# A change to a kernel

A Trainium2 kernel in Tile. Each change is traced through the code before it is run; then its result is given, and at the end why.

## The inputs

From the reference program:

~~~python
kernel_name = 'mk_gnn_resnorm_d1_gnn_r8_82d4e1'
~~~

The reference program's inputs, by name, type and shape:

~~~text
x: float32 [12500, 128]
src: int32 [200000]
dst: int32 [200000]
edge_attr_42: float32 [200000, 42]
edge_weight: float32 [200000]
node_vec: float32 [12500]
L0_gnn_w_rel1: float32 [10, 128, 128]
L0_gnn_root1: float32 [128, 128]
L0_gnn_b1: float32 [128]
L0_gnn_w_rel2: float32 [10, 128, 128]
L0_gnn_root2: float32 [128, 128]
L0_gnn_b2: float32 [128]
~~~

## The kernel

This version passes the check below. Parts that the changes do not touch are left out, as marked.

~~~python
from contextlib import ExitStack
import concourse.bass as bass
import concourse.tile as tile
from concourse import bass_isa, mybir
from concourse.bass import ds
from concourse.masks import make_identity
from concourse._compat import with_exitstack
F32 = mybir.dt.float32
BF16 = mybir.dt.bfloat16
I32 = mybir.dt.int32
AF = mybir.ActivationFunctionType
ALU = mybir.AluOpType
AX = mybir.AxisListType
PSUM = bass.MemoryType.PSUM
DRAM = bass.MemoryType.DRAM
DVE = mybir.EngineType.DVE
SP = mybir.EngineType.SP
P = 128
NREL = 10
EMB = 16
RS = 32
# ... lines 22 to 27 stand in the diff
OB = 7
GQ = 8
GB2 = 8
AHEAD = 1
BEHIND = 2
LAND = 2
DB = 8
Q = 32
L = 40
CT = 128
YB = 512
RN = 2 * YB
RT = 11
REACH = 560
SIGMAS = 4.25
BN = 2 * P
KSEEN = (3, 43)
KGAP = 44
HB = 4
SPLIT = 64
LEAD = 40
LAST = 40
READY = 5
NEAR = 4
GAPW = 112
LOW = 1 << 13
TOPN = (1 << 14) - 1
OFF = 80
EDGE = 2 * OFF + WN
RW = RN + EDGE
W = 128
GT = 125
EPS = 1e-5
FAR = 1 << 20
@with_exitstack
def rgcn_resnorm_kernel(ctx: ExitStack, tc: tile.TileContext, x, src, dst, attr, w_rel1, root1, b1,
                        w_rel2, root2, b2, out):
    nc = tc.nc
    N, C = x.shape
    E = src.shape[0]
    D = attr.shape[1]
    CE = CT * P
    NT = -(-E // P)
    NCH = -(-NT // CT)
    parts = [(t, min(QB, NT - t)) for t in range(0, NT, QB)]
    NPT = len(parts)
    CP = CT // QB
    NPAD = N + W
    starts = list(range(0, N - YB - 2 * P, BN))
# ... lines 77 to 96 left out
    def finished_in(k):
        return -(-done_after(k) // QB) - 1 + BEHIND
    K0, K1 = KSEEN
    seen_from = {k: QB * (finished_in(k) + READY) for k in range(K0, K1 + 1)}
    NR = min(P - 1, 1 + (NT - seen_from[K0]) // RT)
    T0 = NT - RT * NR
    NX = T0 + RT
    ER = RT * P
# ... lines 105 to 107 left out
        return starts[max((k for k in seen_from if seen_from[k] <= t), default=K0) + 1] if t >= NX else starts[KGAP + 1]
    dense = [1 - limit_of(t) / N for t in range(T0, NT)]
    mean = [sum(P * d for d in dense[r * RT:(r + 1) * RT]) for r in range(NR)]
    var = [sum(P * d * (1 - d) for d in dense[r * RT:(r + 1) * RT]) for r in range(NR)]
    cap_of = [min(ER, int(m + SIGMAS * v ** 0.5) + 1) for m, v in zip(mean, var)]
    def extents(a, b, base):
        to, at = [], base
        for r in range(a, b):
            m, d = sum(mean[a:r]), (SIGMAS ** 2 * sum(var[a:r])) ** 0.5
            e, g = sum(mean[a:r + 1]), (SIGMAS ** 2 * sum(var[a:r + 1])) ** 0.5
            to.append((max(base, int(base + m - d) - 1), int(base + e + g) + 3))
        return to
    def row_width(r):
        return int(max(11.6 / dense[t] for t in range(r * RT, r * RT + RT)) + 1.99) if r else GAPW
    def rows_at(u, at):
        rs = [r for r, (lo, hi) in at.items() if lo < u * P + P and hi > u * P]
        return (min(rs), max(rs)) if rs else (max(at), max(at))
    def nodes_at(u, at):
        a, b = rows_at(u, at)
        return STEP * (T0 + RT * a) - OFF, min(N - 1, STEP * (T0 + RT * (b + 1)) + OFF + WN)
    sections, slots, extent = [], 0, [{}, {}]
    for l, (a, last) in enumerate(((0, SPLIT), (SPLIT, NR))):
        while a < last:
            b = a + 1
            while b < last:
                at = dict(enumerate(extents(a, b + 1, 0), a))
                ns = [nodes_at(u, at) for u in range(-(-at[b][1] // P))]
                if max(hi - lo for lo, hi in ns) + row_width(b) > REACH:
                    break
                b += 1
            sections.append((a, slots))
            extent[l].update(enumerate(extents(a, b, slots), a))
            slots = extent[l][b - 1][1]
            a = b
        slots = -(-slots // P) * P
        if not l:
            UX = slots // P
    NT2 = slots // P
    def floor_of(t):
        return starts[sum(done_after(k) <= t for k in range(NBLK - 1))]
    def bounds(t):
        return max(0, t * STEP - OFF, floor_of(t)), min(N - 1, t * STEP + OFF)
    def bounds2(u):
        return nodes_at(u, extent[u >= UX])
    def width2(u):
        a, b = rows_at(u, extent[u >= UX])
# ... lines 154 to 159 stand in the diff
    small = ctx.enter_context(tc.tile_pool(name="small", bufs=2))
    ps_f = ctx.enter_context(tc.tile_pool(name="ps_f", bufs=2, space=PSUM))
    hD = dram.tile([N, C], F32, name="hD")
    hT = dram.tile([C, N], F32, name="hT")
    XH = dram.tile([2 * N, 2 * C], F32, name="XH")
    YD = dram.tile([(N + 1) * NREL, C], F32, name="YD")
    by_node = YD.rearrange("(n r) c -> n (r c)", r=NREL)
    SD = dram.tile([C, NREL, N], F32, name="SD")
    KD = dram.tile([1, L + NT * P + L], F32, name="KD")
    CN = dram.tile([1, NT * P], F32, name="CN")
    counts = dram.tile([RS, NPAD], F32, name="counts")
    fast = ctx.enter_context(ExitStack())
    keep = fast.enter_context(tc.tile_pool(name="keep", bufs=1))
    rows_ = fast.enter_context(tc.tile_pool(name="rows", bufs=2))
    lasting = fast.enter_context(tc.tile_pool(name="lasting", bufs=1))
    gathers = [lasting.tile([P, GQ * C], F32, name=f"g{i}") for i in range(GB)]
    hots_ = [lasting.tile([P, YB], F32, name=f"oh{i}") for i in range(OB)]
    staged = [lasting.tile([P, HB * C], F32, name=f"ys{i}") for i in range(2)]
    turn_of_ = {"g": 0, "oh": 0, "ys": 0}
    def next_of(kind, of):
        turn_of_[kind] += 1
        return of[(turn_of_[kind] - 1) % len(of)]
    first_layer = ExitStack()
    ps_z = first_layer.enter_context(tc.tile_pool(name="ps_z", bufs=1, space=PSUM))
    ps_c = first_layer.enter_context(tc.tile_pool(name="ps_c", bufs=1, space=PSUM))
    prep = first_layer.enter_context(tc.tile_pool(name="prep", bufs=1))
    eqp = first_layer.enter_context(tc.tile_pool(name="eqp", bufs=2))
    ident = const.tile([P, P], F32, name="ident")
    make_identity(nc, ident)
    idxE = keep.tile([P, NT], I32, name="idxE")
    keyE = keep.tile([P, NT], F32, name="keyE")
    wE = keep.tile([P, NT], F32, name="wE")
    moved = keep.tile([P, 2 * G], I32, name="moved")
    movedf = keep.tile([P, 2 * G], F32, name="movedf")
    cc = keep.tile([P, 2, NREL, RW], F32, name="cc")
    def chunk_rows(c):
        return min(CT, NT - c * CT)
    def rows_from(to, a, c, left, n):
        p = chunk_rows(c)
        last = c == NCH - 1
        full = p - 1 if last else p
        nc.sync.dma_start(to[:full, :n], bass.AP(a.tensor, a.offset + c * CE - left, [[P, full], [1, n]]))
        if last:
            m = n
            nc.sync.dma_start(to[full:p, :m], bass.AP(a.tensor, a.offset + E - P - left, [[P, 1], [1, m]]))
    behind = mybir.DependencyInfo(mybir.DependencyClass.NoSync, mybir.DependencyReason.SCHED_ONLY)
# ... lines 206 to 215 left out
    def turned(t, c, shift=0):
# ... lines 217 to 219 left out
        pt = ps_f.tile([P, YB], F32, name="pf")
        nc.tensor.transpose(pt[:, :p], t[:p], ident[:p, :p])
        return pt, t0, p
    def to_edges(to, at, c):
        pt, t0, p = at
        return early(c, nc.vector.tensor_copy(to[:, t0:t0 + p], pt[:, :p]))
    def sources_in(c):
        p = chunk_rows(c)
        s_i = prep.tile([P, P], I32, name="s_i")
# ... lines 229 to 243 left out
    pads = const.tile([P, L + 1], I32, name="pads")
# ... lines 245 to 254 left out
    nc.gpsimd.iota(low, pattern=[[0, 1]], base=16 * (STEP * T0 - OFF), channel_multiplier=16 * STEP * RT,
# ... lines 256 to 258 left out
    bank = ps_c.tile([P, YB], F32, name="bank")
    at = [0]
    def in_bank(n):
        at[0] += n
        assert at[0] <= YB
# ... lines 264 to 268 left out
    nc.vector.tensor_copy(identb, ident)
# ... lines 270 to 282 left out
    flag_i = const.tile([1, 1], I32, name="flag_i")
    b_i = keep.tile([NCH, CT], I32, name="b_i")
    b_r = keep.tile([NCH, CT], I32, name="b_r")
# ... lines 286 to 290 left out
    def places():
# ... lines 292 to 303 left out
        early(0, nc.vector.tensor_scalar(lows, lows, float(P), None, op0=ALU.mult))
# ... lines 305 to 313 left out
        lap_of = keep.tile([NCH, CT], I32, name="lap_of")
# ... lines 315 to 321 left out
        nc.vector.tensor_reduce(worst, off, axis=AX.X, op=ALU.max)
        nc.vector.tensor_tensor(fl[:NCH], fl[:NCH], worst, op=ALU.max)
    limit = keep.tile([P, RT], F32, name="limit")
    rooms = keep.tile([P, 2], F32, name="rooms")
    some = keep.tile([P, 1], F32, name="some")
    def more(to, r, by):
        nc.vector.tensor_scalar(some, place, r - 0.5, float(by), op0=ALU.is_gt, op1=ALU.mult)
        nc.vector.tensor_tensor(to, to, some, op=ALU.add)
    def row_limits():
        tiles = keep.tile([P, RT], F32, name="tiles")
        nc.vector.tensor_scalar(some, place, float(RT), float(T0), op0=ALU.mult, op1=ALU.add)
        nc.vector.tensor_scalar(tiles, columns[:, :RT], some, None, op0=ALU.add)
        nc.vector.memset(limit, 0.0)
        yield 1
        for k, t in seen_from.items():
            if k > K0:
                nc.vector.scalar_tensor_tensor(limit, tiles, t - 0.5, limit, op0=ALU.is_gt, op1=ALU.add)
            if k % 4 == 0:
                yield 1
        nc.vector.tensor_scalar(limit, limit, float(BN), float(starts[K0 + 1]), op0=ALU.mult, op1=ALU.add)
        nc.vector.memset(limit[:1], float(limit_of(T0)))
        yield 1
        nc.vector.tensor_scalar(tiles, limit, -P / N, float(P), op0=ALU.mult, op1=ALU.add)
        nc.vector.tensor_reduce(rooms[:, 0:1], tiles, axis=AX.X, op=ALU.add)
        nc.vector.tensor_tensor(tiles, tiles, tiles, op=ALU.mult)
        nc.vector.tensor_reduce(rooms[:, 1:2], tiles, axis=AX.X, op=ALU.add)
        nc.vector.scalar_tensor_tensor(rooms[:, 1:2], rooms[:, 1:2], -1 / P, rooms[:, 0:1], op0=ALU.mult, op1=ALU.add)
        nc.vector.tensor_scalar(rooms[:, 1:2], rooms[:, 1:2], SIGMAS ** 2, None, op0=ALU.mult)
        yield 1
# ... lines 351 to 353 left out
    def by_relation(a, b, limit=None):
        m, f = moved[:, :b - a], movedf[:, :b - a]
        idx, key = idxE[:, a:b], keyE[:, a:b]
        nc.vector.tensor_scalar(f, key, 0.0, float(KW - 1), op0=ALU.max, op1=ALU.min)
        nc.vector.tensor_scalar(m, f, 171.0, None, op0=ALU.mult)
        nc.vector.tensor_scalar(m, m, 11, None, op0=ALU.arith_shift_right)
        nc.vector.scalar_tensor_tensor(key, m, -float(WN), key, op0=ALU.mult, op1=ALU.add)
        nc.vector.scalar_tensor_tensor(m, idx, float(NREL), m, op0=ALU.mult, op1=ALU.add)
# ... lines 362 to 366 left out
    NC2 = -(-NT2 // P)
# ... lines 368 to 370 left out
    def tile_limits():
# ... lines 372 to 374 left out
        low_of = [-(-extent[r >= SPLIT][r][1] // P) for r in range(NR - 1)]
        low_of[SPLIT - 1] = UX
        high_of = [extent[r >= SPLIT][r][0] // P for r in range(1, NR)]
        for to, first in zip(reach_of, (low_of, high_of)):
            nc.vector.memset(to, 0.0)
            for i, t in enumerate(first):
                nc.vector.scalar_tensor_tensor(to, u, t - 0.5, to, op0=ALU.is_gt, op1=ALU.add)
                if i % 8 == 7:
                    yield 1
        nc.vector.memset(first_of, 0.0)
        was = 0
        for r, to in sections[1:]:
            more(first_of, r, to - was)
            was = to
        nc.vector.tensor_scalar(high, low, -1.0, float(16 * TOPN + 15), op0=ALU.mult, op1=ALU.add)
        a, b = reach_of
        nc.vector.tensor_scalar(a, a, -float(STEP * RT), float(TOPN - (STEP * T0 - OFF)), op0=ALU.mult, op1=ALU.add)
        nc.vector.tensor_scalar(b, b, float(STEP * RT), float(STEP * (T0 + RT) + OFF + WN), op0=ALU.mult, op1=ALU.add)
        nc.vector.tensor_scalar(b, b, float(N - 1), -1.0, op0=ALU.min, op1=ALU.mult)
        nc.vector.tensor_scalar(b, b, float(TOPN), None, op0=ALU.add)
        yield 1
    wsb, rsb, bsb = [], [], []
    def weights_in():
        for l, (wr, ro, bi) in enumerate(((w_rel1, root1, b1), (w_rel2, root2, b2))):
            t = const.tile([P, NREL, C], F32, name=f"w{l}")
            later(nc.sync.dma_start(t, wr.rearrange("r d o -> d r o")))
            wsb.append(t)
            t = const.tile([P, C], F32, name=f"root{l}")
            later(nc.sync.dma_start(t, ro))
            rsb.append(t)
            t = const.tile([P, 1], F32, name=f"b{l}")
            later(nc.sync.dma_start(t, bi.rearrange("(c o) -> c o", o=1)))
            bsb.append(t)
    def argmax(c, ty, v, p, n, pool, ri, top):
        early(c, nc.vector.tensor_reduce(top[:p], v, axis=AX.X, op=ALU.max))
        eq = pool.tile([P, n, NREL], F32, name="eq")
        nc.vector.tensor_tensor(eq[:p], v, top[:p, :, None].to_broadcast([p, n, NREL]), op=ALU.is_equal)
        nc.vector.tensor_tensor(eq[:p], eq[:p], ri[:p, None, :].to_broadcast([p, n, NREL]), op=ALU.mult)
        nc.vector.tensor_reduce(top[:p], eq[:p], axis=AX.X, op=ALU.max)
# ... lines 414 to 424 left out
    def types_in(c):
        p = chunk_rows(c)
        last = c == NCH - 1
        d_i = prep.tile([P, P + L + 1], I32, name="d_i")
# ... lines 429 to 436 left out
    def types_part(c, got, q):
# ... lines 438 to 440 left out
        if q + 2 < P // Q:
            got[2].append(attributes_in(c, q + 2))
    def types_out(c, got):
# ... lines 444 to 446 left out
        d_i, ty, _ = got
# ... lines 448 to 456 left out
    def keys_turned(c, got, d_f):
        p = chunk_rows(c)
        key = prep.tile([P, P], F32, name="key")
        nc.vector.tensor_scalar(key[:p], d_f[:p, :P], d_f[:p, 0:1], None, op0=ALU.subtract)
        nc.vector.scalar_tensor_tensor(key[:p], got[1][:p], float(WN), key[:p], op0=ALU.mult, op1=ALU.add)
        return turned(key, c)
    def checked(c, d_f):
# ... lines 464 to 470 left out
        nc.vector.tensor_reduce(f[:p, 0:1], bad[:p], axis=AX.X, op=ALU.max)
        nc.vector.tensor_tensor(f[:p, 1:2], d_f[:p, P - 1:P], d_f[:p, 0:1], op=ALU.subtract)
        nc.vector.tensor_scalar(f[:p, 1:2], f[:p, 1:2], float(WN) - 0.5, None, op0=ALU.is_gt)
        nc.vector.tensor_reduce(f[:p, 0:1], f[:p], axis=AX.X, op=ALU.max)
# ... lines 475 to 479 left out
    def keys_in(c):
# ... lines 481 to 483 left out
        if c == 0:
            ahead.append(d)
# ... lines 486 to 488 left out
    def same(c, kh, d):
# ... lines 490 to 495 left out
        nc.vector.tensor_tensor(eq[:p], kpP[:p, None, :R].to_broadcast([p, DB, R]), fore, op=ALU.is_equal)
        return eq
    def summed_up(c, eq, d, pc):
        p = window_of(c)[1]
        R = P + L
        if d == 1:
            pc = ps_f.tile([P, 4, P], F32, name="pf")
# ... lines 503 to 507 left out
    def weights_turned(c, held):
# ... lines 509 to 512 left out
        nc.vector.tensor_reduce(cn[:p], pc[:p].rearrange("p k e -> p e k"), axis=AX.X, op=ALU.add)
# ... lines 514 to 524 left out
    def prepared(c):
        got = types_in(c)
        s_i = sources_in(c + 1) if c + 1 < NCH else None
        yield 2
# ... lines 529 to 531 left out
        yield 1
        types_part(c, got, 1)
        yield LAND - 1
        if s_i is not None:
            to_edges(idxE, at, c + 1)
        yield 1
        types_part(c, got, 2)
        yield 1
        types_part(c, got, 3)
        yield 1
        d_f = types_out(c, got)
        at = keys_turned(c, got, d_f)
        yield 1
        checked(c, d_f)
        kh = keys_in(c)
        yield LAND - 1
        to_edges(keyE, at, c)
        pc = eq = None
        yield 1
        for d in range(1, L + 1, DB):
            eq = same(c, kh, d)
            yield 1
            pc = summed_up(c, eq, d, pc)
            yield 1
        yield LAND - 1
        held = [pc]
        del pc
        at = weights_turned(c, held)
        yield LAND
# ... lines 561 to 564 left out
    def rows_dma(sb, dr, k, store):
        n0, n, _ = block(k)
        full = n // P
        pairs = []
        if full:
            pairs.append((sb[:, :full], dr[n0:n0 + full * P, :].rearrange("(t p) c -> p t c", p=P)))
        if n % P:
            pairs.append((sb[:n % P, full], dr[n0 + full * P:n0 + n, :]))
        for a, b in pairs:
            nc.sync.dma_start(b, a) if store else nc.sync.dma_start(a, b)
    zero = const.tile([P, YB], F32, name="zero")
# ... lines 576 to 588 left out
    def features_in(k, l, xb):
# ... lines 590 to 595 left out
        pt = ps_f.tile([P, YB], F32, name="pf")
        for t, h in subs:
            nc.tensor.transpose(pt[:, t * P:t * P + h], xb[:h, t, :], ident[:h, :h])
        nc.scalar.activation(fT[:, :n], pt[:, :n], AF.Copy)
        return fT
    def summed(fT, k, l):
        n0, n, subs = block(k)
        po = ps_f.tile([P, YB], F32, name="pf")
        nc.tensor.matmul(po[:, :n], rsb[l], fT[:, :n], start=True, stop=False)
        nc.tensor.matmul(po[:, :n], ident, acc[:, n0:n0 + n], start=False, stop=True)
# ... lines 606 to 612 left out
    def block_rows(a, k, l):
        n0, n, subs = block(k)
        pr = ps_f.tile([P, 4, C], F32, name="pf")
        for t, h in subs:
            nc.tensor.transpose(pr[:h, t, :], a[:, t * P:t * P + h], ident)
# ... lines 618 to 627 left out
    def normed(k, xb, pr, held=None):
# ... lines 629 to 631 left out
        _, n, subs = block(k)
# ... lines 633 to 646 left out
    HELD = "clamped to a node on the chip"
    def cleared(l, k, h):
        n0, n, _ = block(k)
        o = n0 % RN
        H = NREL // 2
        nc.scalar.activation(cc[:, l, h * H:(h + 1) * H, o:o + n], zero[:, None, :n].to_broadcast([P, H, n]), AF.Copy)
    def sums_stored(k):
        n0, n, _ = block(k)
# ... lines 655 to 665 left out
    def projected(k, l, sums, w=None, f=None, po=None):
        n = block(k)[1]
        if po is None:
            po = ps_f.tile([P, YB], F32, name="pf")
# ... lines 670 to 674 left out
    def gathered(g, j, table, idx, n):
        nc.gpsimd.indirect_dma_start(out=g[:, j * C:(j + n) * C], out_offset=None, in_=table,
                                     in_offset=bass.IndirectOffsetOnAxis(ap=idx, axis=0))
    def hots(keys, weights, cols, n, m):
        oh = next_of("oh", hots_)
        for j in range(n):
            nc.vector.tensor_scalar(oh[:, j * m:(j + 1) * m], cols[:, :m], keys[:, j:j + 1], weights[:, j:j + 1],
                                    op0=ALU.is_equal, op1=ALU.mult)
        return oh
    def offsets(row, t0, n, limits, ring=True):
        lims = [limits(t0 + j) for j in range(n)]
        if ring:
            laps = [lap_of_tile(t0 + j) * RN for j in range(n)]
            lims = [(lo - a, hi - a) for (lo, hi), a in zip(lims, laps)]
            assert all(hi + WN <= RW for _, hi in lims)
        vals = nc.values_load_multi_w_load_instructions(
            row, engines=[DVE], min_val=min(a for a, _ in lims), max_val=max(b for _, b in lims),
            skip_runtime_bounds_check_because="clamped to these nodes on the chip")[1]
        return [nc.s_assert_within(v, a, b, skip_runtime_bounds_check_because="clamped to these nodes on the chip")
                for v, (a, b) in zip(vals, lims)]
    def sum_into(ls, zp, at, off, w):
        m = NREL * w
        if ls.stop - ls.start == 2:
            s = cc[:, :, :, ds(off, w)]
            z = zp[:, at:at + 2 * m].rearrange("c (l r n) -> c l r n", r=NREL, n=w)
        else:
            s = cc[:, ls.start, :, ds(off, w)]
            z = zp[:, at:at + m].rearrange("c (r n) -> c r n", n=w)
        nc.vector.tensor_tensor(s, s, z, op=ALU.add)
    class Later:
        def __init__(self):
            self.due = []
        def at(self, t, f):
            self.due.append((t, f))
        def run(self, t):
            while True:
# ... lines 711 to 724 left out
    def table_rows(a):
        n = min(2 * YB, N - a)
        h = n // P * P
        nc.scalar.dma_start(XH[a:a + n, :C], x[a:a + n, :])
        if h:
            nc.scalar.dma_start(XH[a:a + h, C:].rearrange("(t p) c -> p t c", p=P),
                                zero[:, None, :C].to_broadcast([P, h // P, C]))
        if n - h:
            nc.scalar.dma_start(XH[a + h:a + n, C:], zero[:n - h, :C])
    def layer_1():
# ... lines 735 to 738 left out
        def finish(k, t):
# ... lines 740 to 744 left out
            u = QB if t < NT else 0
# ... lines 746 to 752 left out
            def projected_rows(b, h, r):
                kept_rows()
                m = min(HB, NREL - r) * C
                yb = yb_ if u else next_of("zp", fixed)
                nc.tensor.matmul(yb[:h, :m], fin_a[k][:, b * P:b * P + h], wsb[1][:, r:r + m // C, :], start=True, stop=True)
                unkept.append(lambda: projected_kept(yb, b, h, r))
# ... lines 759 to 766 left out
            def rows_out(_):
                a = fin_a[k]
                pr = ps_f.tile([P, 4, C], F32, name="pf")
                n0, n, subs = block(k)
                for i, h in subs:
                    nc.tensor.transpose(pr[:h, i, :], a[:, i * P:i * P + h], ident)
                po.append(pr)
            def rows_kept(_):
# ... lines 775 to 779 left out
            def features_kept(_):
                n0, n, _ = block(k)
# ... lines 782 to 789 left out
            for j, (b, h, r) in enumerate(groups):
                i = 2 + j if k <= K1 else 1 + j
                todo.at(t + i * u, lambda _, b=b, h=h, r=r: projected_rows(b, h, r))
# ... lines 793 to 796 left out
            if both:
                todo.at(t + u, lambda _: sums_stored(k))
# ... lines 799 to 805 left out
            if k + 1 < NBLK - 1:
                def fetch(t):
                    xbs[k + 1] = rows_in(k + 1)
                def turn(t):
                    n0, n, subs = block(k + 1)
                    pt = ps_f.tile([P, YB], F32, name="pf")
                    for i, h in subs:
                        nc.tensor.transpose(pt[:, i * P:i * P + h], xbs[k + 1][:h, i, :], ident[:h, :h])
                    po.append(pt)
# ... lines 815 to 824 left out
        def kept_rows(_=None):
# ... lines 826 to 828 left out
        yb_ = ps_z.tile([P, YB], F32, name="yb")
# ... lines 830 to 832 left out
        for c in range(1, NCH):
            jobs.job(max(0, (c - 1) * CP - 3) * QB, prepared(c), QB)
        jobs.job(80 * QB, tile_limits(), 2 * QB)
        jobs.job(180 * QB, row_limits(), 2 * QB)
        for n, a in enumerate(range(0, N, 2 * YB)):
            jobs.at((1 + n * 5 // 2) * QB, lambda t, a=a: table_rows(a))
        jobs.at(0, lambda t: nc.scalar.dma_start(YD[:NREL], zero[:NREL, :C]))
        cuts = sorted({NX, NT, *(t for t in seen_from.values() if t > NX)})
        for a, b in zip(cuts, cuts[1:]):
            for m in range(a, b, G):
                jobs.at(max(0, a // QB - 14) * QB, lambda t, m=m, e=min(b, m + G): shifted_rows(m, e, limit_of(m)))
        jobs.at(90 * QB, lambda t: by_relation(T0, NX, limit_of(T0)))
        for n, a in enumerate(range(0, T0, 2 * G)):
            jobs.at((92 + 2 * n) * QB, lambda t, a=a: by_relation(a, min(T0, a + 2 * G)))
        for i, a in enumerate(range(0, NREL * RW, YB)):
            def wipe(t, a=a):
                m = min(YB, NREL * RW - a)
                nc.scalar.activation(cc[:, 1].rearrange("p r n -> p (r n)")[:, a:a + m], zero[:, :m], AF.Copy)
            jobs.at((2 + i) * QB, wipe)
        used = {}
        turn_of_["zp"] = 0
        fixed = [ps_z.tile([P, YB], F32, name=f"zp{i}") for i in range(4)]
        for p in range(-AHEAD, NPT + BEHIND):
# ... lines 856 to 860 left out
            t = p * QB
            if p < NPT:
# ... lines 863 to 868 left out
                slot = [p % 2 * QB + j if plain else 2 * (QB - 1 - j if turn else j) for j in range(n)]
# ... lines 870 to 880 left out
            def products(g, oh, slot, a, b):
                n = parts[p][1]
                for j in range(a, min(b, n)):
                    i = parts[p][0] + j
                    if j % 2 == 0:
                        zps[p, j // 2] = next_of("zp", fixed)
                    zp, o = zps[p, j // 2], j % 2 * 2 * KW
                    for l in (0, 1) if i >= NX else (0,):
                        nc.tensor.matmul(zp[:, o + l * KW:o + (l + 1) * KW], g[:, (slot[j] + l) * C:(slot[j] + l + 1) * C],
                                         oh[:, j * KW:(j + 1) * KW], start=True, stop=True)
            def sums(a, b, then=None):
# ... lines 892 to 896 left out
                if not a and t0 % CT == 0:
                    row = rows_.tile([1, CT], I32, name="row")
# ... lines 899 to 902 left out
                for j in range(a, min(b, n)):
                    i = t0 + j
                    if i and lap_of_tile(i) > lap_of_tile(i - 1):
                        ls = ALL if i >= NX else ONE
                        lap_begun(ls)
                        if lap_of_tile(i) * RN < lap:
                            todo.at(t + 3 * QB, lambda _, ls=ls: edge_cleared(ls))
# ... lines 910 to 912 left out
                if b < QB:
# ... lines 914 to 916 left out
                while done < NBLK and t0 + n >= done_after(done):
                    finish(done, t)
                    done += 1
            if p < NPT - 1:
                sums(0, 2)
                products(*made, 0, 2)
                todo.run(t - QB // 2)
                jobs.run(t)
                sums(2, QB)
                products(*made, 2, QB)
            else:
# ... lines 928 to 931 left out
                sums(2, QB, p < NPT and (lambda: products(*made, 2, QB)))
# ... lines 933 to 941 left out
    for a in range(0, NREL * RW, YB):
        m = min(NREL * RW - a, YB)
# ... lines 944 to 961 left out
    comp = fast.enter_context(tc.tile_pool(name="comp", bufs=1))
    home[0] = comp
    ps_y = fast.enter_context(tc.tile_pool(name="ps_y", bufs=1, space=PSUM))
    banks = [ps_y.tile([P, YB], F32, name=f"zy{i}") for i in range(3)]
    turn_of_["zp"] = 0
    masking = ExitStack()
    ps_m = masking.enter_context(tc.tile_pool(name="ps_m", bufs=1, space=PSUM))
    idxB = comp.tile([P, NT2], I32, name="idxB")
    keyB = comp.tile([P, NT2], F32, name="keyB")
    wB = comp.tile([P, NT2], F32, name="wB")
    rowB = comp.tile([1, NT2], I32, name="rowB")
    mask = ps_m.tile([P, 3 * YB], I32, name="go")
# ... lines 974 to 978 left out
    packed = comp.tile([P, -(-NT2 // P), 2 * P], F32, name="packed")
    edge = STEP * (T0 + RT * SPLIT)
    def brought_together(ready, first):
        EW = P + ER
        spans_ = {}
        at = 0
        for name, m in (("A", EW), ("X", EW), ("Y", EW), ("K", ER), ("S", ER), ("V", ER)):
            spans_[name] = flat[:NR, at:at + m]
            at += m
        A, X, Y, K, S, V = (spans_[n] for n in "AXYKSV")
        Z = comp.tile([P, P], F32, name="Z")[:NR]
        Si = S.bitcast(I32)
# ... lines 991 to 994 left out
        real = E - (NT - RT) * P
        nc.vector.memset(Si[:, real:], -1)
        for to, a, o in ((Si, src, 0), (A[:, P:], CN, 0), (K, KD, L)):
            whole = NR - 1 if to is Si else NR
            for r, n in ((0, NR // 16 * 16), (NR // 16 * 16, whole - NR // 16 * 16)):
                nc.sync.dma_start(to[r:r + n], bass.AP(a.tensor, a.offset + o + (T0 + r * RT) * P, [[ER, n], [1, ER]]))
            if whole < NR:
                nc.sync.dma_start(to[whole:NR, :real], bass.AP(a.tensor, a.offset + o + (NT - RT) * P, [[ER, 1], [1, real]]))
        tri = comp.tile([P, P], F32, name="tri")
        assert at <= FIRST - 4 * BN
        yield 1
# ... lines 1006 to 1008 left out
        for r, _ in sections[1:]:
            nc.vector.memset(tri[:r, r:], 0.0)
        yield 1
        nc.scalar.activation(A[:, :P], zero[:NR, :P], AF.Copy)
        nc.scalar.activation(X[:, :P], zero[:NR, :P], AF.Copy)
        nc.scalar.activation(Y[:, :P], zero[:NR, :P], AF.Copy)
        none = iotaM[:NR, 0:1].to_broadcast([NR, ER])
        lims = mask[:NR, :RT].bitcast(F32)
        nc.vector.tensor_copy(lims, limit[:NR])
        shaped = [a.rearrange("r (t e) -> r t e", e=P) for a in (skip, V, Si)]
        lims = lims[:, :, None].to_broadcast([NR, RT, P])
        nc.vector.tensor_tensor(shaped[0], shaped[2], lims, op=ALU.is_lt)
        for a in range(0, RT, 4):
            pt = ps_f.tile([P, YB], F32, name="pf")
            n = min(RT - a, 4)
# ... lines 1024 to 1029 left out
        yield 1
        before = mask[:NR, :ER].bitcast(F32)
        for j in range(RT):
            for a in range(0, ER, YB):
                lo, hi = max(a, j * P), min(a + YB, ER)
# ... lines 1035 to 1037 left out
            if j in (1, 4):
                yield 1
        nc.vector.scalar_tensor_tensor(A[:, P:], Si, 128.0, A[:, P:], op0=ALU.mult, op1=ALU.add)
        nc.vector.scalar_tensor_tensor(K, K, low[:NR], none, op0=ALU.subtract, op1=ALU.max)
        f = comp.tile([P, 4], F32, name="fB")
# ... lines 1043 to 1048 left out
        po = ps_f.tile([P, YB], F32, name="pf")
        nc.tensor.matmul(po[:NR, :3], tri[:NR, :NR], f[:NR, :3], start=True, stop=True)
        nc.vector.scalar_tensor_tensor(before, before, float(LOW), K, op0=ALU.mult, op1=ALU.add)
        yield 1
# ... lines 1053 to 1056 left out
        start = comp.tile([P, 4], I32, name="start")
# ... lines 1058 to 1062 left out
        d0, d1 = X.bitcast(I32), Y.bitcast(I32)
        nc.vector.scalar_tensor_tensor(d0[:, P:], before, f[:NR, 2:3], V, op0=ALU.add, op1=ALU.mult)
        yield 1
        go, gl = mask[:NR, :EW - KW], Z.bitcast(I32)
        assert 64 < KW < P
        for s in range(11):
# ... lines 1069 to 1078 left out
            yield 1
            c = max(m, KW)
            for to, a in ((d1, d0), (A, A)):
                if near:
                    nc.vector.copy_predicated(to[:, l - m:KW - m], gl[:, l:KW], a[:, l:KW])
                nc.vector.copy_predicated(to[:, c - m:EW - m], go[:, c - KW:], a[:, c:])
            d0, d1 = d1, d0
            yield 1
# ... lines 1087 to 1097 left out
        yield 1
        n = -(-NT2 // P)
        assert sorted(first) == list(range(n))
        hots = [t[:, :EW].rearrange("r (c t) -> r c t", t=P) for t in (X, Y)]
        both = bass.AP(A.tensor, A.offset, [A.ap[0], [far, 2], [1, EW]])
        def put(i, c):
            u0, u1 = c * P, min(NT2, c * P + P) - 1
            p = u1 + 1 - u0
            m = max(-(-(P - 1 + cap_of[r]) // P) for r in range(rows_at(u0, extent[u0 >= UX])[0], rows_at(u1, extent[u1 >= UX])[1] + 1))
            assert m * P <= EW
            o = i * (EW // P)
            assert o + EW // P <= EW - KW
            qc = mask[:, o:o + EW // P].bitcast(F32)
            nc.vector.tensor_scalar(qc[:NR, :m], columns[:NR, :m], f[:NR, 3:4], -float(u0), op0=ALU.add, op1=ALU.add)
            hot = hots[i % 2]
            nc.vector.tensor_tensor(hot[:, :m], columns[:NR, None, :].to_broadcast([NR, m, P]),
                                    qc[:NR, :m, None].to_broadcast([NR, m, P]), op=ALU.is_equal)
            pp = ps_f.tile([P, YB], F32, name="pf")
            for j in range(m):
                nc.tensor.matmul(pp[:p, :2 * P], hot[:, j, :p], both[:, :, j * P:(j + 1) * P], start=(j == 0), stop=(j == m - 1))
            nc.scalar.activation(packed[:p, c], pp[:p, :2 * P], AF.Copy)
        put(0, first[0])
        yield 1
        head = listed(first[0])
        for i, c in enumerate(first[1:]):
            put(i + 1, c)
            next(head, None)
            yield 1
        for _ in head:
            yield 1
        ready.add(first[0])
        for c in first[1:]:
            yield from listed(c)
            ready.add(c)
    def listed(c):
        u0 = c * P
        p = min(P, NT2 - u0)
        la, lk = packed[:, c, :P], packed[:, c, P:]
        li = comp.tile([P, P], I32, name="li")
        s_f = comp.tile([P, P], F32, name="bs_f")
        nc.vector.tensor_copy(li[:p], la[:p])
        si = comp.tile([P, P], I32, name="si")
        ki = comp.tile([P, P], I32, name="ki")
        dn = comp.tile([P, P], F32, name="dn")
        nc.vector.tensor_scalar(si[:p], li[:p], 7, None, op0=ALU.arith_shift_right)
        nc.vector.tensor_scalar(s_f[:p], si[:p], float(N - 1), float(NREL), op0=ALU.min, op1=ALU.mult)
        nc.vector.tensor_copy(ki[:p], lk[:p])
        nc.vector.tensor_scalar(si[:p], ki[:p], 15, None, op0=ALU.bitwise_and)
        nc.vector.tensor_tensor(s_f[:p], s_f[:p], si[:p], op=ALU.subtract)
        nc.vector.tensor_scalar(s_f[:p], s_f[:p], NREL + 15.0, NREL * N + NREL - 1.0, op0=ALU.add, op1=ALU.min)
        ps = ps_f.tile([P, YB], F32, name="pf")
# ... lines 1149 to 1155 stand in the diff
                if vals[i] != vals[i - 1]:
                    nc.vector.tensor_scalar(b[:, 3:4], place, i - 0.5, float(vals[i] - vals[i - 1]), op0=ALU.is_gt, op1=ALU.mult)
                    nc.vector.tensor_tensor(to, to, b[:, 3:4], op=ALU.add)
# ... lines 1159 to 1167 stand in the diff
        pk = ps_f.tile([P, YB], F32, name="pf")
        nc.tensor.transpose(pk[:, :p], key[:p], ident[:p, :p])
        v = comp.tile([P, P], F32, name="vB")
# ... lines 1171 to 1177 stand in the diff
        w = comp.tile([P, P], F32, name="tri")
        nc.vector.tensor_scalar(w[:p], li[:p], 1.0, None, op0=ALU.max)
        nc.vector.reciprocal(w[:p], w[:p])
        nc.vector.tensor_tensor(w[:p], w[:p], v[:p], op=ALU.mult)
        yield 1
        nc.vector.tensor_copy(keyB[:, u0:u0 + p], pk[:, :p])
        pw = ps_f.tile([P, YB], F32, name="pf")
        nc.tensor.transpose(pw[:, :p], w[:p], ident[:p, :p])
        yield 1
        nc.vector.tensor_copy(wB[:, u0:u0 + p], pw[:, :p])
        yield 1
    def flagged():
        pf = ps_f.tile([P, YB], F32, name="pf")
        nc.tensor.transpose(pf[0:1, :P], fl, ident)
        flag_f = const.tile([1, 1], F32, name="flag_f")
        nc.vector.tensor_reduce(flag_f, pf[0:1, :P], axis=AX.X, op=ALU.max)
# ... lines 1194 to 1208 stand in the diff
            order = []
            while sum(u[2] for u in order) < LEAD:
                order.append(rest[0].pop(0))
            end = []
            while sum(u[2] for u in end) < LAST:
                end.insert(0, rest[0].pop())
            owed = 0.0
            while rest[0] or rest[1]:
                l = 1 if rest[1] and (not rest[0] or owed >= 0) else 0
                if l and not rest[0]:
# ... lines 1219 to 1225 stand in the diff
            mean += 1
        bunches = [(False, t, min(QB, b - t), WN) for a, b in ((T0, NX), (0, T0)) for t in range(a, b, QB)]
        plain = len(bunches)
        bunches += order
        NB = len(bunches)
        issued = [0]
        for _, _, n, _ in bunches:
            issued.append(issued[-1] + n)
        NG = issued[-1]
        def reach(b):
            second, t0, n, w = b
            r = [(bounds2 if second else bounds)(t) for t in range(t0, t0 + n)]
            return min(lo for lo, _ in r), max(hi for _, hi in r) + w
        reaches = [reach(b) for b in bunches]
        cuts = list(range(0, N, BN)) + [a for a in range(0, N, P) if abs(a - edge) < BN]
        cuts = sorted(set(cuts))
        ranges.append([(a, b - a) for a, b in zip(cuts, cuts[1:] + [N])])
        NB2 = len(cuts)
        touching = [[p for p, (lo, hi) in enumerate(reaches) if lo < a + n and hi > a] for a, n in ranges[-1]]
        done_at = [1 + max(t) for t in touching]
        first_at = [min(t) for t in touching]
        AH, BE = 3, 2
        todo, jobs = Later(), Later()
        finals = sorted(range(NB2), key=lambda k: (done_at[k], k))
        heavy = [k for k in finals if block(k)[0] + block(k)[1] > first_sum]
        opening = issued[plain - AH]
        due_at = [issued[max(0, first_at[k] - AH - 2)] for k in range(NB2)]
        for j, k in enumerate(heavy):
            due_at[k] = min(due_at[k], opening + 12 * j - 12)
        begin = sorted(range(NB2), key=lambda k: (due_at[k], k))
        xs = [comp.tile([P, 2, C], F32, name=f"x{i}") for i in range(3)]
        vs = [every[:, FIRST - 4 * BN:FIRST - 3 * BN].rearrange("p (t c) -> p t c", c=C)]
        os_ = [comp.tile([P, 2, C], F32, name=f"o{i}") for i in range(2)]
        hs = [every[:, FIRST - (i + 1) * BN:FIRST - i * BN] for i in range(3)]
        held = [every[:, i * NREL * BN:(i + 1) * NREL * BN].rearrange("p (r n) -> p r n", r=NREL) for i in range(2)]
        turn_of_.update(x=0, v=0, o=0, h=0, sd=0)
        xbs, fTs, sds = {}, {}, {}
        whole, alone = set(), []
        def features_in_turn(j):
            if j < NB2:
                k = begin[j]
                n0, n, _ = block(k)
                fTs[k] = next_of("h", hs)
                nc.sync.dma_start(fTs[k][:, :n], hT[:, n0:n0 + n])
        def begun(j):
            k = begin[j]
            n0, n, _ = block(k)
            po = ps_f.tile([P, YB], F32, name="pf")
# ... lines 1274 to 1280 left out
        def seen_in(j):
            if j < len(heavy):
                k = heavy[j]
                n0, n, _ = block(k)
                sds[k] = next_of("sd", held)
                nc.sync.dma_start(sds[k][:, :, :n], SD[:, :, n0:n0 + n])
        def seen(j, i):
            k = heavy[j]
            n0, n, _ = block(k)
# ... lines 1290 to 1292 left out
            def added(_):
# ... lines 1294 to 1296 left out
        def finish(j):
# ... lines 1298 to 1300 left out
            pr = ps_f.tile([P, 4, C], F32, name="pf")
            for b, h in subs:
                nc.tensor.transpose(pr[:h, b, :], acc2[:, n0 + b * P:n0 + b * P + h], ident)
            normed(k, xbs.pop(k), pr, (next_of("v", vs), next_of("o", os_)))
            rows_in_turn(j + 3)
        rowP = comp.tile([1, 2 * CT], I32, name="rowP")
# ... lines 1307 to 1315 left out
                flag_i[0:1, 0:1], min_val=0, max_val=1, skip_runtime_bounds_check_because=HELD)[1][0]
        flag_value = []
        flag = None
        gs, ohs, zps, offs = {}, {}, {}, {}
        used_ = {}
        ready = set()
        wanted = list(dict.fromkeys(c for second, t0, n, _ in bunches if second for c in (t0 // P, (t0 + n - 1) // P)))
        jobs.job(0, brought_together(ready, wanted), QB)
        made = i = ended = begins = 0
        opened = None
        for p in range(-AH, NB + BE):
            if p == plain - AH:
                assert wanted[0] in ready
                masking.close()
                ps_n = fast.enter_context(tc.tile_pool(name="ps_n", bufs=1, space=PSUM))
                banks[:] = [next_of("zp", banks) for _ in banks] + [ps_n.tile([P, YB], F32, name=f"zq{j}") for j in range(2)]
                turn_of_["zp"] = 0
                alone.append(ps_n.tile([P, YB], F32, name="alone"))
                for j in range(len(heavy)):
                    todo.at(i + 6 + 12 * j, lambda i, j=j: seen(j, i))
            if p + AH < NB:
                second, t0, n, w = bunches[p + AH]
                keys, weights = (keyB, wB) if second else (keyE, wE)
                assert not second or {t0 // P, (t0 + n - 1) // P} <= ready
                ohs[p + AH] = hots(keys[:, t0:t0 + n], weights[:, t0:t0 + n], columns, n, w)
            if p == -AH:
                jobs.run(0)
            while begins < NB2 and due_at[begin[begins]] <= i:
                begun(begins)
                begins += 1
            if p < 0:
                continue
            if p < NB:
                second, t0, n, w = bunches[p]
                oh = ohs.pop(p)
                zps[p] = zp = next_of("zp", banks)
                for j in range(n):
                    if made % GQ == 0:
                        g = next_of("g", gathers)
                        turn = used_[id(g)] = 1 - used_.get(id(g), 1)
                    at = GQ - 1 - made % GQ if turn else made % GQ
                    made += 1
                    t = t0 + j
                    if second:
                        gathered(g, at, YD[:, :], idxB[:, t:t + 1], 1)
                    else:
                        gathered(g, at, YD[:NREL * (limit_of(t) + 1), :] if t >= T0 else YD[:, :], idxE[:, t:t + 1], 1)
# ... lines 1363 to 1370 stand in the diff
                flagged()
                flag = i
            elif flag is not None and not flag_value and i >= flag + 20 * QB:
                flag_value.append(flag_loaded())
            jobs.run(i)
            if opened is None and wanted[0] in ready:
                opened = i
                for j in range(2):
# ... lines 1379 to 1385 stand in the diff
                            m = min(GB2, (UX if t < UX else NT2) - t)
                            assert {t // P, (t + m - 1) // P} <= ready
                            vals = offsets(rowB[:, t:t + m], t, m, bounds2, False)
                        else:
                            m = min(GB2, (NX if t >= T0 else T0) - t)
                            vals = offsets(rowP[:, t:t + m], t, m, bounds, False)
                        offs = {k: v for k, v in offs.items() if k[0] and (k[1] >= UX) != (t >= UX)}
                        offs.update({(second, t + d): v for d, v in enumerate(vals)})
                    s = acc2[:, ds(offs[second, t], w)]
                    nc.vector.tensor_tensor(s, s, zps[q][:, j * w:(j + 1) * w], op=ALU.add)
                del zps[q]
            todo.run(i)
            summed_to = min(zps, default=min(p + 1, NB))
            while ended < NB2 and done_at[finals[ended]] <= summed_to and (finals[ended] in whole or finals[ended] not in heavy):
                finish(ended)
                ended += 1
        assert not jobs.due and not todo.due and ended == NB2
        return flag_value[0]
    flag = layer_2()
    in_order.close()
    fast.close()
    gp = ctx.enter_context(tc.tile_pool(name="gp", bufs=2))
    ga = ctx.enter_context(tc.tile_pool(name="ga", bufs=1))
    home[0] = ga
    gps = ctx.enter_context(tc.tile_pool(name="gps", bufs=1, space=PSUM))
    acc = ga.tile([P, NPAD], F32, name="acc")
    def window(b0, k):
        return nc.s_assert_within(b0 + k * W, 0, N - 1, skip_runtime_bounds_check_because=(
            "a tile's last window starts at or before its greatest node"))
    def relations(ty, dt):
        o = gp.tile([P, RS], dt, name="rel" + ("b" if dt == BF16 else "f"))
        nc.vector.tensor_scalar(o, iota[:, :RS], ty, None, op0=ALU.is_equal)
        return o
    def each_tile(before, stages):
        with tc.For_i(0, E, GT) as e:
            d_i = gp.tile([P, 1], I32, name="gd_i")
            nc.sync.dma_start(d_i[:GT], dst[ds(e, GT)].rearrange("(e o) -> e o", o=1))
            a = gp.tile([P, 1, D], F32, name="ga")
            nc.sync.dma_start(a[:GT, 0], attr[ds(e, GT), :])
            ty = gp.tile([P, 1], F32, name="gty")
            nc.vector.memset(ty, 0.0)
            argmax(2, ty[:GT], a[:GT, :, EMB:EMB + NREL], GT, 1, gp, riota,
                   gp.tile([P, 1], F32, name="gtop"))
            d = gp.tile([P, 1], F32, name="gd")
            mx = gp.tile([P, 2], F32, name="gmx")
            nc.vector.memset(d, -1.0)
            nc.vector.memset(mx[:, 1:2], -float(FAR))
# ... lines 1433 to 1440 left out
            bw = gp.tile([P, 2], I32, name="gbw")
# ... lines 1442 to 1461 left out
    def g_count(d, rel, off):
        oh = gp.tile([P, W], BF16, name="gohb")
        nc.vector.tensor_scalar(oh, iota, d, None, op0=ALU.is_equal)
        pc = gps.tile([P, W], F32, name="gpc")
        nc.tensor.matmul(pc[:RS], rel, oh, start=True, stop=True)
        nc.vector.tensor_tensor(acc[:RS, ds(off, W)], acc[:RS, ds(off, W)], pc[:RS], op=ALU.add)
    def g_before(table):
        def before(e, ty):
            rel = relations(ty, F32)
            pt = gps.tile([P, P], F32, name="gpt")
            nc.tensor.transpose(pt[:RS], rel, ident)
# ... lines 1473 to 1476 left out
            s_i = gp.tile([P, 1], I32, name="gs_i")
# ... lines 1478 to 1480 left out
            nc.gpsimd.indirect_dma_start(out=g[:GT], out_offset=None, in_=table,
                                         in_offset=bass.IndirectOffsetOnAxis(ap=s_i[:GT], axis=0))
# ... lines 1483 to 1494 left out
    def g_messages(l):
        def messages(st):
            _, v, g, ty = st
# ... lines 1498 to 1500 left out
            for r in range(NREL):
# ... lines 1502 to 1506 left out
                nc.tensor.transpose(pt, gr, ident)
# ... lines 1508 to 1514 left out
    def g_add(d, ms, off):
        oh = gp.tile([P, W], F32, name="gohf")
        nc.vector.tensor_scalar(oh, iota, d, None, op0=ALU.is_equal)
        pc = gps.tile([P, W], F32, name="gpc")
        nc.tensor.matmul(pc, ms, oh, start=True, stop=True)
# ... lines 1520 to 1535 left out
def kernel(**inputs):
# ... lines 1537 to 1543 left out
    for name in _INS:
        a = _np.ascontiguousarray(inputs[name])
        arrays[f"in_{name}_dram"] = a
        args.append(nc.dram_tensor(f"in_{name}_dram", a.shape, _mybir.dt.from_np(a.dtype), kind="ExternalInput").ap())
    shape = _np.shape(inputs["x"])
    args.append(nc.dram_tensor("out_0_dram", shape, _mybir.dt.float32, kind="ExternalOutput").ap())
# ... lines 1550 to 1553 left out
~~~

## The check

Each version is built for the chip and then run in the instruction-level simulator with its race detector on. The run must end, and the outputs must be finite and agree with the reference within bounds. A version can fail by a data race, a semaphore race, a deadlock, NaN or inf, wrong values, a read of memory that it has not written, or a refusal by the build. The simulator fills memory that was never written with NaN and refuses most reads of bytes that still belong to an earlier tile. Tile gives a tile its slot at its first write; tiles of one tag take their slots in the order in which the code first writes them, while other ready work may be reordered; a deadlock over slots is found when the kernel is built. The race detector takes semaphore waits and drains, with what follows from them, as order. Queue order serves between TensorE's matmuls and transposes, except in the row-tile case below; on another engine it does not order a compute instruction's write after an earlier compute instruction's read, whatever the distance. It also counts as data races, when nothing orders them, two engines on one PSUM bank and 32-partition quadrant, reads included; two matmuls from different row tiles of one tiling mode into one bank and quadrant; and two Pool instructions in which different Q7 cores both read or both write the same 16 partitions, the cores being counted from each operand's start partition. A wait on an engine's compute instruction covers its earlier compute instructions. Most reads of SBUF or PSUM bytes last written under another tensor's name are refused, padding included.

## Change 1, to the kernel above

~~~diff
--- before.py
+++ after.py
@@ -22,6 +22,7 @@
 WN = 12
 KW = NREL * WN
 WMAX = 120
+GROUPS = ((4, 38.6), (2, 20.8))
 G = 16
 QB = 4
 GB = 6
@@ -154,6 +155,21 @@
         w = max(row_width(r) for r in range(a, b + 1))
         assert w <= WMAX
         return w
+    def group_at(u, end):
+        for n, m in GROUPS:
+            if u % P + n <= P and u + n <= end:
+                a, b = rows_at(u, extent[u >= UX])[0], rows_at(u + n - 1, extent[u >= UX])[1]
+                if a:
+                    w = int(m / min(dense[a * RT:(b + 1) * RT]) + 2.99)
+                    if w <= WMAX:
+                        return n, w
+        return 1, width2(u)
+    groups2, u = [], 0
+    while u < NT2:
+        n, w = group_at(u, UX if u < UX else NT2)
+        groups2.append((u, n, w))
+        u += n
+    width_of = {u + j: w for u, n, w in groups2 for j in range(n)}
     const = ctx.enter_context(tc.tile_pool(name="const", bufs=1))
     dram = ctx.enter_context(tc.tile_pool(name="dram", bufs=1, space=DRAM))
     fin = ctx.enter_context(tc.tile_pool(name="fin", bufs=1))
@@ -1149,7 +1165,8 @@
         nc.tensor.transpose(ps[:, :p], s_f[:p], ident[:p, :p])
         nc.vector.tensor_scalar(si[:p], ki[:p], 4, None, op0=ALU.arith_shift_right)
         b = comp.tile([P, 4], F32, name="bB")
-        bi = comp.tile([P, 1], I32, name="biB")
+        key = comp.tile([P, P], F32, name="keyb")
+        firsts, lasts = key[0:1], dn[0:1]
         def by_tile(to, vals):
             nc.vector.memset(to, float(vals[0]))
             for i in range(1, p):
@@ -1159,9 +1176,26 @@
         nc.vector.tensor_reduce(b[:p, 0:1], si[:p], axis=AX.X, op=ALU.max)
         nc.vector.tensor_scalar(b[:p, 0:1], b[:p, 0:1], reach_of[1][:p, c:c + 1], reach_of[0][:p, c:c + 1],
                                 op0=ALU.max, op1=ALU.min)
-        nc.vector.tensor_scalar(bi[:p], b[:p, 0:1], -1.0, float(TOPN), op0=ALU.mult, op1=ALU.add)
-        nc.scalar.dma_start(rowB[:, u0:u0 + p], bi[:p])
-        key = comp.tile([P, P], F32, name="keyb")
+        nc.tensor.transpose(ps[0:1, P:P + p], b[:p, 0:1], ident[:p, :p])
+        yield 1
+        runs = []
+        for u, n, _ in groups2:
+            if u0 <= u < u0 + p:
+                if runs and runs[-1][1] == n:
+                    runs[-1][2] += 1
+                else:
+                    runs.append([u - u0, n, 1])
+        for a, n, m in runs:
+            to = firsts[:, a:a + m * n]
+            if n == 1:
+                nc.vector.tensor_copy(to, ps[0:1, P + a:P + a + m])
+            else:
+                nc.vector.tensor_reduce(lasts[:, :m], ps[0:1, P + a:P + a + m * n].rearrange("p (m n) -> p m n", n=n), axis=AX.X, op=ALU.max)
+                nc.vector.tensor_copy(to.rearrange("p (m n) -> p m n", n=n), lasts[:, :m, None].to_broadcast([1, m, n]))
+        nc.tensor.matmul(ps[:p, 2 * P:2 * P + 1], firsts[:, :p], ident[0:1, 0:1], start=True, stop=True)
+        nc.vector.tensor_scalar(rowB[:, u0:u0 + p], firsts[:, :p], -1.0, float(TOPN), op0=ALU.mult, op1=ALU.add)
+        yield 1
+        nc.vector.tensor_copy(b[:p, 0:1], ps[:p, 2 * P:2 * P + 1])
         nc.vector.tensor_scalar(key[:p], si[:p], -1.0, b[:p, 0:1], op0=ALU.mult, op1=ALU.add)
         yield 1
         nc.vector.tensor_copy(idxB[:, u0:u0 + p], ps[:, :p])
@@ -1171,7 +1205,7 @@
         nc.vector.tensor_scalar(v[:p], la[:p], 0.5, None, op0=ALU.is_gt)
         nc.vector.tensor_tensor(dn[:p], key[:p], v[:p], op=ALU.mult)
         nc.vector.tensor_reduce(b[:p, 1:2], dn[:p], axis=AX.X, op=ALU.max)
-        by_tile(b[:, 2:3], [width2(u) - 0.5 for u in range(u0, u0 + p)])
+        by_tile(b[:, 2:3], [width_of[u] - 0.5 for u in range(u0, u0 + p)])
         nc.vector.tensor_tensor(b[:p, 1:2], b[:p, 1:2], b[:p, 2:3], op=ALU.is_gt)
         nc.vector.tensor_tensor(fl[:p], fl[:p], b[:p, 1:2], op=ALU.max)
         nc.vector.tensor_scalar(li[:p], li[:p], P - 1, None, op0=ALU.bitwise_and)
@@ -1194,15 +1228,7 @@
         nc.vector.tensor_copy(flag_i, flag_f)
     def layer_2():
         def units(a, b):
-            u, r = a, []
-            while u < b:
-                w = width2(u)
-                n = 1
-                while u + n < b and n < min(QB, YB // w) and width2(u + n) == w:
-                    n += 1
-                r.append((True, u, n, w))
-                u += n
-            return r
+            return [(True, u, n, w) for u, n, w in groups2 if a <= u < b]
         walks = [units(0, UX), units(UX, NT2)]
         def taken_in_turns(mean):
             rest = [list(walk) for walk in walks]
@@ -1219,7 +1245,7 @@
                     return None
                 u = rest[l].pop(0)
                 order.append(u)
-                owed = min(owed + u[2] * (mean - 3 * u[3] - 125), mean)
+                owed = min(owed + u[2] * (mean - 3 * u[3] / u[2] - 125), mean)
             return order + end
         mean = 125
         while not (order := taken_in_turns(mean)):
@@ -1363,8 +1389,9 @@
                     gs[j] = g, at
                 for j in range(n):
                     g, at = gs.pop(j)
-                    nc.tensor.matmul(zp[:, j * w:(j + 1) * w], g[:, at * C:(at + 1) * C], oh[:, j * w:(j + 1) * w],
-                                     start=True, stop=True)
+                    o = 0 if second else j * w
+                    nc.tensor.matmul(zp[:, o:o + w], g[:, at * C:(at + 1) * C], oh[:, j * w:(j + 1) * w],
+                                     start=not second or j == 0, stop=not second or j == n - 1)
                 i = issued[p + 1]
             if flag is None and i >= NG - 28 * QB:
                 assert not jobs.due
@@ -1379,7 +1406,7 @@
                     seen_in(j)
             for q in [q for q in sorted(zps) if q <= p - (1 if p >= NB - 4 else BE)]:
                 second, t0, n, w = bunches[q]
-                for j in range(n):
+                for j in range(1 if second else n):
                     t = t0 + j
                     if (second, t) not in offs:
                         if second:
~~~

### Trace

1. Hunks in order.
- `GROUPS` is a new constant.
- `group_at`, `groups2` and `width_of` are host-side lists built from `extent`, `dense` and `UX`.
- `bi` goes. `key` (tag `keyb`) moves up, and `firsts = key[0:1]`, `lasts = dn[0:1]` are aliases.
- The `rowB` DMA is replaced by a transpose into `ps[0:1, P:P+p]`, VectorE reduces and copies, a K=1 matmul into `ps[:p, 2P:2P+1]`, a VectorE write of `rowB`, and two more yields.
- `by_tile` takes `width_of`.
- `units` filters `groups2`, and `owed` charges per group.
- Matmuls of `second` bunches accumulate at column 0 of `zp`.
- One sum into `acc2` is made per second-layer group.

2. Do the groups fit the tables? `u % P + n <= P` keeps a group inside one 128-tile chunk, and `u + n <= end` keeps it inside its walk. `UX` is a multiple of `P`. Width is at most 120, so a group of 4 fills 480 of 512 columns in `oh`, and `columns[:, :m]` needs 120. `zp` holds `w` columns. All indices fit.

3. Do `runs` rebuild each chunk exactly? For groups 1,1,4,4,2 from u0 the entries are `[0,1,2]`, `[2,4,2]`, `[10,2,1]`. They are contiguous, and since no group crosses a chunk they cover all p columns. `firsts[:, :p]` is therefore written entirely before the matmul reads it. `lasts[:, :m]` is written by the reduce just before the copy reads it. No unwritten byte is read.

4. Is the offset right? `si` holds TOPN minus node, so the maximum over a group gives its lowest starting node, and `rowB = -firsts + TOPN` restores it. An empty tile clamps to its highest node and so cannot lower the minimum. `key = -si + b` is then node minus group start. The K=1 matmul with `ident[0:1, 0:1]` returns `firsts` to partitions 0..p-1 multiplied by 1.0. Values are integers below 16384.

5. Could the group start leave the bounds asserted for its first tile? `offsets` asserts `bounds2(t)` for the first tile. The group minimum is at most the first tile's clamped start, and every other tile's lower limit is no smaller. It stays within. `acc2` needs off + w up to N - 1 + 120. `NPAD` is N + 128; the allocation of `acc2` is left out, and the earlier widths had the same cap of 120.

6. Is the accumulation sound? The n matmuls of a `second` bunch follow one another into the same `zp` columns, the first with `start`, the last with `stop`. The Trainium skill's PSUM page says `first_mm` clears the bits of the whole bank on the quadrants written, so another group still open there would have its partial sum overwritten by its next matmul without `first_mm`. `zp` is a bank of its own and has one group at a time. For a `second` bunch the sum reads `zps[q][:, 0:w]` once with `offs[second, t0]`; the old sums of j > 0 are gone, so nothing is counted twice or left unread.

7. The new writes into `ps` each start a group in the bank holding the transposed `s_f`. Does that damage it? Only bits are cleared, not data, and nothing later accumulates on columns 0..p-1. VectorE reads of `ps` alternate with PE writes, and Tile orders same-bank pairs within a tensor. K=1 and K=128 operands both start at partition 0, so no second row tile arises.

8. Is each new operand legal? The transpose has input [p,1], identity [p,p] and output [1,p], the form `flagged` uses. VectorE reads one PSUM tensor per instruction. `rowB` is int32 in SBUF, written at fp32-to-int conversion of integers. The removed `nc.scalar.dma_start` took a wait with it, but the new producer is a VectorE instruction that Tile tracks against the register load of `rowB`.

9. WAR on the aliases: `key[:p]` is written after the matmul and the `rowB` instruction read `firsts`, with names on the same tile, so Tile sees both. `dn[:p]` is rewritten after the copy from `lasts`. Each is covered by tile access history.

10. The added yields could break `assert wanted[0] in ready`. From the inputs, N is 12500 and E is 200000, so NT is 1563, T0 about 166 and `plain` about 45. That gives about 42 job steps before p = 42. Printed yields before `listed` finishes: 7 up to the scan, 22 in it, 2 after, 5 with the puts. `listed` now has 6 yields instead of 4; 5 pass in `next(head, None)`, so one extra remains, 37 in all. Hidden yields could use the margin of about four, but the change costs one step.

11. Later chunks take 6 steps each, about 30 for five. The second is needed only after `LEAD` = 40 tiles, about 10 or more bunches past `plain`. Loads of 8 offsets can straddle a chunk, for example tiles 122 to 129, but the next chunk in a walk is ready long before 128 tiles are consumed. The readiness asserts appear to hold.

12. `ps` now lives across three yields, and `ps_f` has two slots. In the `head` steps: `ps`, then put A, then put B before `idxB` is copied out. B waits for the slot of `ps`. Does the release of `ps` need B? It needs the `firsts` matmul (issued before B), the copy into `b`, `key`, and the `idxB` copy on VectorE. Put C's `hot` buffer is A's, already read. None depends on B, so no cycle shows. `begun` and `finish` also take `pf`; what `in_order` constrains and who reads `po` in `begun` stand in left-out lines. If order were fixed and VectorE read `po` there, a cycle could arise.

13. Could `offs` lose an entry? A load at t covers t..t+7, and a same-walk reload happens only when the next group's first tile is missing. Walks are monotonic, so dropped ones are past.

14. Weighing: no certain fault is found. The riskiest new access is `ps` held over more yields in a two-slot tag, closed by the `idxB` copy needing no later tile. Second comes the `ready` assert, third the slot cycle if ordering is strict. The forecast is a pass, with deadlock as the chief alternative.

Verdict before the run: it passes the check (chance of passing: 69 in 100).

### Result

The version passed the check. It also gave the right result on a Trainium2 chip.

## Why change 1 passed

A near version deadlocked:

~~~text
DeadlockException: Deadlock detected!
Tile pf_20175 (needed by I-20176, InstMatmult from kernel.py::1133) is waiting for a slot of tag 'pf' (without tag= or offset=, a tile's tag is its name) of pool 'ps_f' (bufs=2); all of that tag's slots are held by pf_20123, pf_20130.
If the tiles on a line above must be live at the same time, raise bufs= for their tag or give some of them another tag.
  line 1578, in kernel: with _tile.TileContext(nc) as tc:
~~~

From that version to this one:

~~~diff
--- before.py
+++ after.py
@@ -1177,6 +1177,5 @@
         nc.vector.tensor_scalar(b[:p, 0:1], b[:p, 0:1], reach_of[1][:p, c:c + 1], reach_of[0][:p, c:c + 1],
                                 op0=ALU.max, op1=ALU.min)
-        pb = ps_f.tile([P, YB], F32, name="pf")
-        nc.tensor.transpose(pb[0:1, :p], b[:p, 0:1], ident[:p, :p])
+        nc.tensor.transpose(ps[0:1, P:P + p], b[:p, 0:1], ident[:p, :p])
         yield 1
         runs = []
@@ -1190,12 +1189,12 @@
             to = firsts[:, a:a + m * n]
             if n == 1:
-                nc.vector.tensor_copy(to, pb[0:1, a:a + m])
+                nc.vector.tensor_copy(to, ps[0:1, P + a:P + a + m])
             else:
-                nc.vector.tensor_reduce(lasts[:, :m], pb[0:1, a:a + m * n].rearrange("p (m n) -> p m n", n=n), axis=AX.X, op=ALU.max)
+                nc.vector.tensor_reduce(lasts[:, :m], ps[0:1, P + a:P + a + m * n].rearrange("p (m n) -> p m n", n=n), axis=AX.X, op=ALU.max)
                 nc.vector.tensor_copy(to.rearrange("p (m n) -> p m n", n=n), lasts[:, :m, None].to_broadcast([1, m, n]))
-        nc.tensor.matmul(pb[:p, P:P + 1], firsts[:, :p], ident[0:1, 0:1], start=True, stop=True)
+        nc.tensor.matmul(ps[:p, 2 * P:2 * P + 1], firsts[:, :p], ident[0:1, 0:1], start=True, stop=True)
         nc.vector.tensor_scalar(rowB[:, u0:u0 + p], firsts[:, :p], -1.0, float(TOPN), op0=ALU.mult, op1=ALU.add)
         yield 1
-        nc.vector.tensor_copy(b[:p, 0:1], pb[:p, P:P + 1])
+        nc.vector.tensor_copy(b[:p, 0:1], ps[:p, 2 * P:2 * P + 1])
         nc.vector.tensor_scalar(key[:p], si[:p], -1.0, b[:p, 0:1], op0=ALU.mult, op1=ALU.add)
         yield 1
~~~

The place most likely to break is the `ps_f` pool: tag `pf`, `bufs=2`. While `listed` of the first chunk is suspended at its yields, `put` runs between them, and each `put` needs a `pf` tile for `pp`.

The line that keeps it right is `nc.tensor.transpose(ps[0:1, P:P + p], b[:p, 0:1], ident[:p, :p])`, along with the matmul into `ps[:p, 2 * P:2 * P + 1]`. Both results go into unused columns of `ps`, which is live anyway until `nc.vector.tensor_copy(idxB[:, u0:u0 + p], ps[:, :p])`. `listed` then holds one slot across these yields. Each `pp` takes the other and frees it after the copy to `packed`.

The near version took a second tile, `pb = ps_f.tile([P, YB], F32, name="pf")`. Its last reader came two yields later. In its build, `pf_20175` found both slots held by `pf_20123` and `pf_20130`. Counted back from the header of the second diff, the message's line 1133 is the matmul into `pp` in `put`, so the waiting tile is `pp`; the two holders fit `ps` and `pb`, the tiles that `listed` still holds at that yield. The readers that would free those two are written after that `put`. The message shows that they did not run ahead of it; the lines setting up `in_order` are left out.

The deciding rule, that a tile waits while all slots of its tag are held, comes from the message.

The trace in hindsight. The outcome was right, but step 12, which examined the deciding place, closed it on wrong slot reasoning. "B waits for the slot of `ps`" is false: put A's tile is freed after its copy to `packed`, so B can take that slot while `ps` stays held. "then put A, then put B before `idxB` is copied out" undercounts: three yields separate them, so by step 10's five puts there are three. "None depends on B, so no cycle shows" held for this version, even in the written order; the near version's message shows a deadlock over its own tiles.

Step 2's "`UX` is a multiple of `P`" is false: `slots` is rounded to a multiple of `P`, and `UX = slots // P` is a count of tiles. It did no harm, since `u + n <= end` alone keeps a group from crossing `UX`. Step 10's T0 and `plain` and its hidden yields were guesses, and step 12's remark on `begun` rested on left-out lines. The pass settles the `ready` assert and the slot doubt.

To carry over. When a generator that yields to other code gains a PSUM tile, count the tiles of that tag held across each yield and leave a slot free for whatever the interleaved code allocates; reusing spare columns of a tile already live adds no slot.
